# A change to a kernel

A Trainium2 kernel in raw Bass. Each change is traced through the code before it is run; then its result is given, and at the end why.

## The inputs

The reference program's inputs, by name, type and shape:

~~~text
x: float32 [8, 256, 256]
ctx_1024: float32 [8, 120, 256]
L0_attn_Wq: float32 [256, 1024]
L0_attn_Wk: float32 [256, 1024]
L0_attn_Wv: float32 [256, 1024]
L0_attn_Wo: float32 [1024, 256]
L0_attn_bo: float32 [256]
L0_xattn_Wq: float32 [256, 256]
L0_xattn_Wk: float32 [256, 256]
L0_xattn_Wv: float32 [256, 256]
L0_xattn_gru_wih: float32 [768, 256]
L0_xattn_gru_whh: float32 [768, 256]
L0_xattn_gru_bih: float32 [768]
L0_xattn_gru_bhh: float32 [768]
L0_xattn_slot_norm_w: float32 [256]
L0_xattn_input_norm_w: float32 [256]
L0_ffn_gate_w: float32 [256, 8]
L0_ffn_gate_b: float32 [8]
L0_ffn_sh_w1: float32 [256, 1024]
L0_ffn_sh_b1: float32 [1024]
L0_ffn_sh_w2: float32 [1024, 256]
L0_ffn_sh_b2: float32 [256]
L0_ffn_ew1: float32 [8, 256, 1024]
L0_ffn_eb1: float32 [8, 1024]
L0_ffn_ew2: float32 [8, 1024, 256]
L0_ffn_eb2: float32 [8, 256]
~~~

## The kernel

This version passes the check below. Parts that the changes do not touch are left out, as marked.

~~~python
import itertools
from contextlib import ExitStack
import concourse.bass as bass
from concourse import mybir
F32 = mybir.dt.float32
F16 = mybir.dt.float16
BF16 = mybir.dt.bfloat16
U32 = mybir.dt.uint32
I32 = mybir.dt.int32
ALU = mybir.AluOpType
ACT = mybir.ActivationFunctionType
AX = mybir.AxisListType.X
P = 128
WS = 64.0
# ... lines 15 to 17 left out
TOP_EPS = 1e-9
# ... lines 19 to 26 left out
def decoder_layer(nc, a, out):
    PE, SC, VE, PO, SY = nc.tensor, nc.scalar, nc.vector, nc.gpsimd, nc.sync
    NB, S, D = a["x"].shape
# ... lines 30 to 32 left out
    E, _, I = a["L0_ffn_ew1"].shape
    T = NB * S
    NT, DC, IC = T // P, D // P, I // P
# ... lines 36 to 38 left out
    GT = 512
    NG = T // GT
# ... lines 41 to 43 left out
    TG = GT // P
    NTILE = 2 * T // P + E - 1
    SCALE = float(HD) ** -0.5
    XSCALE = float(D) ** -0.5
    top = ExitStack()
    with top:
        def sb(ctx, name, shape, dt=F32):
            return ctx.enter_context(nc.sbuf_tensor(name, shape, dt))
        def sem(name):
            return top.enter_context(nc.semaphore(name))
        ps = top.enter_context(nc.psum_tensor("ps", [P, 8, 512], F32))
        ident = sb(top, "ident", [P, P])
        ones = sb(top, "ones", [P, P])
# ... lines 57 to 65 stand in the diff
        sw = sb(top, "sw", [P, 8 * I], F16)
        piece = sb(top, "piece", [P, 2, I])
        xg = [sb(top, f"xg{u}", [P, D]) for u in range(2)]
        gw = sb(top, "gw", [P, DC, E])
        gwh = [sb(top, f"gw_{i}", [P, DC, E], F16) for i in range(2)]
        gb = sb(top, "gb", [P, E])
        b1s = sb(top, "b1s", [P, IC])
        b1e = sb(top, "b1e", [P, E, IC])
        b2s = sb(top, "b2s", [P, D])
        same_e = sb(top, "same_e", [P, E])
        upto_e = sb(top, "upto_e", [P, E, E])
        iota_r = sb(top, "iota_r", [P, E])
        ramp_i = sb(top, "ramp_i", [P, NTILE], I32)
        st2 = [sb(top, f"st{u}", [P, TG, 6]) for u in range(2)]
        mv2 = [sb(top, f"mv2{u}", [P, TG, 2]) for u in range(2)]
        ve2 = [sb(top, f"ve2{u}", [P, TG]) for u in range(2)]
        rs2 = [sb(top, f"rs2{u}", [P, TG]) for u in range(2)]
        def batch_xT(i, b):
            return xT[:, b * S // GT, i, :, b * S % GT:b * S % GT + S]
        def part(t, at, n, dt=F32):
            v = t if t.dtype == dt else t.bitcast(dt)
            size = 2 if dt == F16 else 4
            return v[:, at // size:at // size + n]
        sw_flat = sw[:, :]
# ... lines 90 to 99 stand in the diff
            PO.memset(ident[:, :], 0.0).then_inc(const_fill, 1)
            PO.wait_ge(const_fill, 1)
            PO.affine_select(out=ident[:, :], in_=ident[:, :], compare_op=ALU.not_equal, fill=1.0, base=0,
                             pattern=[[-1, P]], channel_multiplier=1).then_inc(const_cut, 1)
            PO.memset(mask[:, :], 0.0).then_inc(const_fill, 1)
            PO.memset(ones[:, :], 1.0).then_inc(const_fill, 1)
            PO.memset(powh[:, :], -0.5).then_inc(const_fill, 1)
            PO.wait_ge(const_fill, 4)
            for at in (0, 2 * P):
                PO.affine_select(out=mask[:, at:at + P], in_=mask[:, at:at + P], compare_op=ALU.is_ge, fill=-1e9, base=0,
                                 pattern=[[-1, P]], channel_multiplier=1).then_inc(const_cut, 1)
            PO.memset(zrow[:, :], 0.0).then_inc(const_fill, 1)
            PO.iota(iotai[:, :], pattern=[[-1, E]], base=E, channel_multiplier=0).then_inc(const_fill, 1)
            PO.iota(ramp_i[:, :], pattern=[[1, NTILE]], base=0, channel_multiplier=0).then_inc(const_fill, 1)
        def constants_vector():
            VE.wait_ge(const_fill, 6)
            VE.tensor_copy(iota_r[:, :], iotai[:, :]).then_inc(const_ve, 1)
        bih = sb(top, "bih", [P, 6])
        bhh = sb(top, "bhh", [P, 6])
        nw = sb(top, "nw", [P, 2, DC])
        wn = [part(sw_flat, 6 * I * i, 6 * D).rearrange("p (g n) -> p g n", n=D) for i in range(2)]
        wk, wq = (part(sw_flat, 12 * I + 2 * I * i, DC * D).rearrange("p (c n) -> p c n", c=DC) for i in range(2))
        wv = part(piece_flat, 0, DC * D).rearrange("p (c n) -> p c n", c=DC)
        ctxt = part(slots_flat, 0, NB * D).rearrange("p (b n) -> p b n", b=NB)
        xw_in = sem("xw_in")
        NLOAD = 10
        def context_loads():
# ... lines 127 to 138 left out
            for n, (dst, src) in enumerate(loads):
                SY.dma_start(dst, src, allow_slow_non_contiguous=n >= 6).then_inc(xw_in, 16)
# ... lines 141 to 244 left out
        def context_biases():
            VE.wait_ge(xw_in, 16 * NLOAD)
            VE.tensor_tensor(b_tz[:, :], bih[:, :], bhh[:, :], ALU.add).then_inc(bias_done, 1)
# ... lines 248 to 259 left out
        def context_mean():
            VE.wait_ge(c_sq, NB)
            VE.tensor_scalar(ssc[0:M, :], ssc[0:M, :], 1.0 / D, RMS_EPS, ALU.mult, ALU.add).then_inc(c_eps, 1)
# ... lines 263 to 294 left out
            VE.scalar_tensor_tensor(vw_part(i, 1), ps[0:M, vw_bank(i), 0:3 * P], WS, vw_part(i, 0), ALU.mult,
                                    ALU.subtract).then_inc(vw_lo, 1)
# ... lines 297 to 303 stand in the diff
            pT = sb(c, "pT", [P, 2, 384])
            oT = [sb(c, f"oT{i}", [P, PAIRS, S], F16) for i in range(2)]
# ... lines 306 to 341 left out
            def attention_sync():
# ... lines 343 to 345 left out
                SY.dma_start(xs[:, 0:2, :], xv[:, 0:2, :]).then_inc(x_in[0], 16)
                SY.dma_start(into[WQ], wv["q"]).then_inc(w_in[WQ], 16)
                SY.dma_start(into[WV], wv["v"]).then_inc(w_in[WV], 16)
                SY.dma_start(xs[:, 4:NT, :], xv[:, 4:NT, :]).then_inc(x_in[2], 16)
# ... lines 350 to 356 stand in the diff
                             a["L0_attn_Wk"].rearrange("(c p) n -> p c n", p=P)).then_inc(w_in[WK], 16)
                SC.dma_start(xs[:, 2:4, :], xv[:, 2:4, :]).then_inc(x_in[1], 16)
# ... lines 359 to 361 left out
                SC.dma_start(bo[:, :], bo_row.broadcast_to((P, D))).then_inc(bo_in, 16)
            def attention_pool():
# ... lines 364 to 370 left out
                def add_bias(b):
                    PO.wait_ge(x_turned, b + 1)
                    PO.wait_ge(bo_in, 16)
                    rows = xs[:, 2 * b:2 * b + 2, :]
                    PO.tensor_tensor(rows, rows, bo[:, :].unsqueeze(1).broadcast_to((P, 2, D)),
                                     ALU.add).then_inc(bo_added, 1)
# ... lines 377 to 379 left out
                for j in range(FIRST, LAST + 1):
# ... lines 381 to 384 left out
                    if batch_ending(j - 1) is not None:
                        root(batch_ending(j - 1))
# ... lines 387 to 393 stand in the diff
                    bank = input_bank(b)
                    shares = (b - X_EARLY) * PAIRS // 2 - 5
                    if shares > 0:
                        PE.wait_ge(xw_out, shares)
                    for ch in range(DC):
                        for t in range(S // P):
                            tr = PE.transpose(ps[:, bank, ch * S + t * P:ch * S + t * P + P],
                                              xs[:, 2 * b + t, ch * P:ch * P + P], ident[:, :])
# ... lines 402 to 568 left out
            def attention_vector():
# ... lines 570 to 580 left out
                def masks(m, h):
# ... lines 582 to 587 left out
                    for t in range(2):
                        r = query_tile(t)
                        VE.tensor_tensor_reduce(prob[m % 3][:, h, r], ps[:, 2 + h, r], mask[:, r], -1.0, HIGHEST,
                                                ALU.add, ALU.min, nmx[m % 2][:, h, t:t + 1]).then_inc(masked, 1)
                def reciprocals(m):
# ... lines 593 to 595 left out
                    VE.reciprocal(rden[m % 2][:, :, :], den[m % 2][:, :, :]).then_inc(recip, 1)
# ... lines 597 to 613 left out
                def add_projection(b):
                    rows = xs[:, 2 * b:2 * b + 2, :]
                    VE.wait_ge(bo_added, b + 1)
                    VE.wait_ge(y_mm, SHARES * (b + 1))
                    VE.scalar_tensor_tensor(rows, ps[:, 7, :].rearrange("p (t n) -> p t n", n=D), 1 / WS, rows, ALU.mult,
                                            ALU.add).then_inc(y_added, 1)
                    VE.wait_ge(y_added, b + 1)
                    for t in range(2):
                        VE.bn_stats(bst[:, t, :], xs[:, 2 * b + t, :]).then_inc(y_stat, 1)
# ... lines 623 to 628 left out
                    VE.tensor_scalar(ve[:, :].unsqueeze(2), mv[:, :, 1:2], LN_EPS, None,
                                     ALU.add).then_inc(y_stat, 1)
# ... lines 631 to 687 left out
        tri_made, id_made = sem("tri_made"), sem("id_made")
# ... lines 689 to 692 left out
        s_out, r_line = sem("s_out"), sem("r_line")
# ... lines 694 to 704 left out
        def norm_back(g):
            PE.wait_ge(s_out, 2 * (STEPS - NG + g + 1))
# ... lines 707 to 714 left out
        def norm_sum(g):
            rows = xs[:, g * TG:(g + 1) * TG, :]
            VE.wait_ge(n_back, g + 1)
            VE.tensor_tensor(rows, ps[:, norm_pair(g):norm_pair(g) + 2, :].rearrange("p b (t d) -> p (b t) d", d=D),
                             rows, ALU.add).then_inc(n_sum, 1)
            VE.wait_ge(n_sum, g + 1)
            for t in range(TG):
                VE.bn_stats(st2[g % 2][:, t, :], xs[:, g * TG + t, :]).then_inc(n_stat, 1)
# ... lines 723 to 728 left out
            VE.tensor_scalar(ve2[g % 2][:, :].unsqueeze(2), mv2[g % 2][:, :, 1:2], LN_EPS, None,
                             ALU.add).then_inc(n_stat, 1)
# ... lines 731 to 770 left out
        def norm_logits(g):
            VE.wait_ge(gate_mm, g + 1)
            VE.scalar_tensor_tensor(lg[:, g * TG:(g + 1) * TG, :],
                                    ps[:, norm_pair(g), 0:TG * E].rearrange("p (t e) -> p t e", e=E), 1 / WS,
                                    gb[:, :].unsqueeze(1).broadcast_to((P, TG, E)), ALU.mult,
# ... lines 776 to 783 stand in the diff
            PO.wait_ge(tri_made, 3)
            PO.affine_select(out=tri, in_=tri, compare_op=ALU.is_gt, fill=0.0, base=0, pattern=[[1, P]],
                             channel_multiplier=-1).then_inc(tri_made, 1)
            PO.affine_select(out=lg, in_=lg, compare_op=ALU.not_equal, fill=1.0, base=0, pattern=[[-E, NT], [-1, E]],
                             channel_multiplier=1).then_inc(tri_made, 1)
            PO.affine_select(out=upto_e[:, :, :], in_=upto_e[:, :, :], compare_op=ALU.is_ge, fill=0.0, base=0,
                             pattern=[[1, E], [-1, E]], channel_multiplier=0).then_inc(tri_made, 1)
        def routing_constants_end():
            by_te = "p (t e) -> p t e"
            PO.wait_ge(const_ve, 2)
            PO.tensor_copy(earlier.rearrange(by_te, e=E),
                           same_e[:, :].unsqueeze(1).broadcast_to((P, NT, E))).then_inc(tri_made, 1)
            PO.wait_ge(tri_made, 7)
            PO.affine_select(out=earlier.rearrange(by_te, e=E), in_=earlier.rearrange(by_te, e=E),
# ... lines 798 to 805 stand in the diff
        LODGERS = {LATE + 2: (LATE - 4, LATE - 3), LATE + 4: (LATE - 2, LATE - 1), LATE + 6: (LATE + 3, LATE + 4)}
        def piece_home(q):
            def place_of(w, e):
                return part(w[:, e, :, :].rearrange("p c n -> p (c n)"), 0, I)
# ... lines 810 to 812 left out
            if r < LATE:
                k = r % 6
                return k, (piece[:, k, :] if k < 2 else place_of(e2[k - 2], E - 2) if k < 4 else
                           place_of(e1[k - 4], E - 1))
# ... lines 817 to 822 left out
        def load_piece(q):
# ... lines 824 to 829 left out
            if q == SHARED_PIECES + 2:
                SY.wait_ge(s_out, 2 * STEPS)
            if q == SHARED_PIECES + LATE + 2:
                SY.wait_ge(n_back, NG)
            if q == SHARED_PIECES + LATE + 3:
                SY.wait_ge(r_line, WEIGHED)
            gone = [p for p in range(q) if piece_home(p)[0] == k]
            if gone:
                SY.wait_ge(p_lo, gone[-1] + 1)
            if j < DC:
                SY.dma_start(home, w1.rearrange("(c p) n -> p c n", p=P)[:, j, :]).then_inc(p_in[k], 16)
# ... lines 841 to 861 left out
        with ExitStack() as c:
# ... lines 863 to 894 left out
            def slots_tensor():
# ... lines 896 to 988 left out
                PE.wait_ge(h_out, 2 * NG)
# ... lines 990 to 1028 left out
            def slots_scalar():
# ... lines 1030 to 1056 left out
                def gate_r(n, ch):
# ... lines 1058 to 1061 left out
                    SC.activation(tr_[:, :], ps[:, 0, :], ACT.Tanh, bias=b_tz[:, ch:ch + 1],
                                  scale=0.5 / WS).then_inc(tr_out, 1)
                def gate_z(n, ch):
# ... lines 1065 to 1068 left out
                    SC.activation(tz[:, :], ps[:, 1, :], ACT.Tanh, bias=b_tz[:, DC + ch:DC + ch + 1],
                                  scale=0.5 / WS).then_inc(tz_out, 1)
                def hidden_n(n, ch):
# ... lines 1072 to 1075 left out
                    SC.activation(hn[:, :], ps[:, 2, :], ACT.Identity, bias=bhh[:, 2 * DC + ch:2 * DC + ch + 1],
                                  scale=0.5 / WS).then_inc(hn_out, 1)
# ... lines 1078 to 1122 left out
            def slots_sync():
                SY.dma_start(gw[:, :, :], a["L0_ffn_gate_w"].rearrange("(c p) e -> p c e", p=P)).then_inc(gate_in, 16)
# ... lines 1125 to 1135 left out
            def slots_pool():
# ... lines 1137 to 1141 left out
                def difference(n, ch):
# ... lines 1143 to 1146 left out
                    PO.tensor_tensor(dl[:, :], slots[:, n % NG, ch, :], nn[:, :], ALU.subtract).then_inc(dl_out, 1)
# ... lines 1148 to 1169 left out
            def slots_vector():
                def low_part(n):
                    VE.wait_ge(h_hi, n + 1)
                    if n >= NG:
                        VE.wait_ge(xn_mm, 2 * (n - NG + 1))
                    VE.tensor_tensor(sh[n % NG][1][:, :, :], slots[:, n % NG, :, :], sh[n % NG][0][:, :, :],
                                     ALU.subtract).then_inc(h_lo, 1)
                def mean_square(n):
# ... lines 1178 to 1180 left out
                    VE.tensor_scalar(msq[:, :], ps[:, 6, 0:TG], 1.0 / D, RMS_EPS, ALU.mult, ALU.add).then_inc(r_msq, 1)
# ... lines 1182 to 1192 left out
                def denominators(n):
# ... lines 1194 to 1196 left out
                    VE.reciprocal(grec[0:M, :], gden[0:M, :]).then_inc(g_rec, 1)
                def column_sums(n):
                    VE.wait_ge(cs_mm, n + 1)
                    VE.tensor_scalar(cse[:, :], ps[:, 6, TG:2 * TG], SUM_EPS, None, ALU.add).then_inc(c_eps2, 1)
# ... lines 1201 to 1203 left out
                    VE.reciprocal(crec[:, :], cse[:, :]).then_inc(c_rec, 1)
# ... lines 1205 to 1213 left out
                def candidate(n, ch):
# ... lines 1215 to 1217 left out
                    VE.scalar_tensor_tensor(t1[:, :], tr_[:, :], 1.0, hn[:, :], ALU.add, ALU.mult).then_inc(t1_out, 1)
# ... lines 1219 to 1222 left out
                    VE.scalar_tensor_tensor(t2[:, :], ps[:, 3, :], 1 / WS, t1[:, :], ALU.mult,
                                            ALU.add).then_inc(t2_out, 1)
                def new_slots(n, ch):
# ... lines 1226 to 1228 left out
                    VE.scalar_tensor_tensor(dl[:, :], tz[:, :], 1.0, dl[:, :], ALU.add, ALU.mult).then_inc(u_out, 1)
                    VE.wait_ge(u_out, m + 1)
                    VE.scalar_tensor_tensor(slots[:, n % NG, ch, :], dl[:, :], 0.5, nn[:, :], ALU.mult,
                                            ALU.add).then_inc(s_out, 1)
# ... lines 1233 to 1290 left out
        with ExitStack() as c:
            e1 = [sb(c, f"e1_{i}", [P, E, DC, I], F16) for i in range(2)]
# ... lines 1293 to 1297 left out
            shared = [xT[:, g, :, :, :].rearrange("p i c t -> p (i c t)").bitcast(F32).rearrange(
# ... lines 1299 to 1305 left out
            yo = [part(slots_flat, 4 * D * u, D) for u in range(2)]
# ... lines 1307 to 1309 left out
            def route(*shape):
# ... lines 1311 to 1315 left out
                v = part(e2[half][:, E - 1, :, :].rearrange("p c n -> p (c n)"), 4 * at, n)
                return v if len(shape) == 1 else v.rearrange("p (a b) -> p a b", b=shape[1])
            pe_, w0, w1, d2, hot0, hot1, both, bf = (route(NT, E) for _ in range(8))
            hot = (hot0, hot1)
            cmp1, up8, cmp2 = route(E, NT), route(E, E), route(NTILE, E)
# ... lines 1321 to 1332 stand in the diff
            H_low = [sem("H_low_pool"), sem("H_low_vector")]
            rows_in = [sem(f"rows_in{u}") for u in range(2)]
            rows_out = [sem(f"rows_out{u}") for u in range(2)]
# ... lines 1336 to 1347 stand in the diff
                        return 0
                    m += ahead
                    return min(5 * m // 6 if m <= 12 else 10 + (11 * (m - 12) + 9) // 10, 4 * E)
                return range(before_block(m), before_block(m + 1))
            def tile_rows(i):
# ... lines 1353 to 1365 stand in the diff
                    PO.wait_ge(H_hi, m + 1)
                    if m >= 3:
# ... lines 1368 to 1375 left out
                PO.wait_ge(r_line, ROUTED)
                def scatter(t, k, done):
                    PO.indirect_dma_start(rows_x, bass.IndirectOffsetOnAxis(ap=idx0[:, k, t:t + 1], axis=0),
                                          xs_row[:, t, :], None).then_inc(done, 16)
                parts = (range(FIRST_PART), range(FIRST_PART, NT))
                for n, tiles_in in enumerate(parts):
                    for t in tiles_in:
                        scatter(t, 0, scattered[n])
# ... lines 1384 to 1391 stand in the diff
                def up(m):
                    g, k = m // IC, m % IC
# ... lines 1394 to 1423 left out
                def counts():
                    PE.wait_ge(tri_made, 8)
                    PE.wait_ge(gate_out, NG)
# ... lines 1427 to 1445 left out
            def ffn_scalar():
                SC.wait_ge(b_in, 48)
                SC.wait_ge(s_out, 2 * STEPS)
                for m in range(MS):
# ... lines 1450 to 1453 left out
                    SC.activation(hf[m % 2], ps[:, m % 2, :], ACT.Gelu_apprx_tanh, bias=b1s[:, k:k + 1],
                                  scale=1 / WS).then_inc(H_gelu, 1)
# ... lines 1456 to 1465 left out
                    if m == 10:
                        SC.wait_ge(r_line, 2)
                        SC.activation(pe_, lg, ACT.Exp).then_inc(r_exp, 1)
                        SC.wait_ge(r_line, 7)
                        SC.activation(p2, m2, ACT.Exp).then_inc(r_exp, 1)
# ... lines 1471 to 1475 left out
            def choose_experts():
                favour = iota_r[:, :].unsqueeze(1).broadcast_to((P, NT, E))
                VE.wait_ge(gate_out, NG)
                VE.tensor_reduce(s1, lg, AX, ALU.max).then_inc(r_line, 1)
                VE.wait_ge(r_line, 1)
                VE.tensor_tensor(lg, lg, bc(s1), ALU.subtract).then_inc(r_line, 1)
# ... lines 1482 to 1484 left out
                VE.tensor_reduce(r0, w0, AX, ALU.max).then_inc(r_line, 1)
                VE.wait_ge(r_line, 4)
                VE.tensor_tensor(hot[0], w0, bc(r0), ALU.is_equal).then_inc(r_line, 1)
                VE.wait_ge(r_line, 5)
                VE.scalar_tensor_tensor(d2, hot[0], LOWEST, lg, ALU.mult, ALU.add).then_inc(r_line, 1)
                VE.wait_ge(r_line, 6)
                VE.tensor_reduce(m2, d2, AX, ALU.max).then_inc(r_line, 1)
# ... lines 1492 to 1496 left out
                VE.tensor_reduce(r1, w1, AX, ALU.max).then_inc(r_line, 1)
                VE.wait_ge(r_line, 10)
# ... lines 1499 to 1567 stand in the diff
                    VE.wait_ge(O_mm, m - 2)
                    VE.tensor_tensor(hh[m % 3][1], hf[m % 2], hh[m % 3][0], ALU.subtract).then_inc(H_low[1], 1)
                norm_scale(1)
                for m in range(MS):
# ... lines 1572 to 1587 left out
                        norm_low(3)
# ... lines 1589 to 1598 stand in the diff
                        cut_low(SHARED_PIECES + r)
# ... lines 1600 to 1604 left out
            def experts_sync():
# ... lines 1606 to 1625 stand in the diff
                    skip_runtime_bounds_check_because="a count of at least zero, cut at E - 1 where it is made",
                    bass_reorder=False)
                return list(values)
            def experts_tensor():
# ... lines 1630 to 1652 left out
                def tile_pair(up, e_up, down, e_down):
# ... lines 1654 to 1656 left out
                    if down is not None:
                        PE.wait_ge(U_lo, down + 1)
                        PE.wait_ge(U_hi, down + 1)
                        if down >= 2:
                            PE.wait_ge(D_out, down - 1)
                    if up == 0:
                        PE.wait_ge(H_gelu, MS)
                    if up == 1:
                        PE.wait_ge(O_out, NG - 1)
                    if down == 0:
                        PE.wait_ge(O_out, NG)
# ... lines 1668 to 1681 left out
                PE.wait_ge(r_line, TILES_KNOWN)
# ... lines 1683 to 1697 left out
            def experts_scalar():
# ... lines 1699 to 1703 left out
                def front(i):
                    for q in range(2):
                        z = zf[:, q * GT:(q + 1) * GT]
# ... lines 1707 to 1710 left out
                        SC.wait_ge(D_mm, i - 1)
# ... lines 1712 to 1717 stand in the diff
                front(0)
                turned(2)
                front(1)
# ... lines 1721 to 1728 stand in the diff
                    if i >= 2:
# ... lines 1730 to 1732 left out
                def biased(i, e):
                    u = i % 2
                    for q in range(2):
                        z = zf[:, q * GT:(q + 1) * GT].rearrange("p (k t) -> p k t", k=4)
                        bias = b1e[:, bass.ds(e, 1), 4 * q:4 * q + 4].squeeze(1).unsqueeze(2).broadcast_to((P, 4, P))
# ... lines 1738 to 1740 left out
                        VE.scalar_tensor_tensor(z, ps[:, 2 * u + q, :].rearrange("p (k t) -> p k t", k=4), 1 / WS,
                                                bias, ALU.mult, ALU.add).then_inc(U_bias, 1)
# ... lines 1743 to 1746 left out
                def back(i, e):
# ... lines 1748 to 1751 left out
                    if i >= 2:
                        VE.wait_ge(rows_out[u], 16 * (i // 2))
                    VE.scalar_tensor_tensor(yo[u][:, :], ps[:, 4 + u, 0:D], 1 / WS, b2e[:, bass.ds(e, 1), :].squeeze(1),
                                            ALU.mult, ALU.add).then_inc(D_out, 1)
                VE.wait_ge(r_line, TILES_KNOWN)
                expert = experts_from(mybir.EngineType.DVE, 0)
                turned(0)
# ... lines 1759 to 1770 stand in the diff
                    if i + 2 < NTILE:
                        if (i + 2) % LOADED == 0:
                            expert += experts_from(mybir.EngineType.DVE, i + 2)
                        biased(i + 2, expert[i + 2])
# ... lines 1775 to 1809 stand in the diff
                    if q >= 2:
                        VE.wait_ge(f_shift, q - 1)
                    for t in range(q * CT, (q + 1) * CT):
                        VE.bn_aggr(mv3[:, t % 4, :], st3[:, t % 4, :]).then_inc(f_stat, 1)
                    VE.wait_ge(f_stat, FSTAT * q + 2 * CT)
                    u = slice(q % 2 * CT, q % 2 * CT + CT)
                    VE.tensor_scalar(ve3[:, u, :], mv3[:, u, 1:2], LN_EPS, None, ALU.add).then_inc(f_stat, 1)
                    if q >= 1:
                        shift(q - 1)
                shift(CHUNKS - 1)
            def shift(q):
                u = slice(q % 2 * CT, q % 2 * CT + CT)
                VE.wait_ge(f_rstd, q + 1)
                if q >= 2:
# ... lines 1824 to 1829 stand in the diff
                    PO.wait_ge(f_stat, FSTAT * (q + 1))
                    if q >= 2:
# ... lines 1832 to 1846 stand in the diff
            experts_vector()
# ... lines 1848 to 1872 left out
~~~

## The check

Each version is built for the chip and then run in the instruction-level simulator with its race detector on. The run must end, and the outputs must be finite and agree with the reference within bounds. A version can fail by a data race, a semaphore race, a deadlock, NaN or inf, wrong values, a read of memory that it has not written, or a refusal by the build. The simulator fills memory that was never written with NaN and refuses most reads of bytes that still belong to an earlier tile. The race detector takes semaphore waits and drains, with what follows from them, as order. Queue order serves between TensorE's matmuls and transposes, except in the row-tile case below; on another engine it does not order a compute instruction's write after an earlier compute instruction's read, whatever the distance. It also counts as data races, when nothing orders them, two engines on one PSUM bank and 32-partition quadrant, reads included; two matmuls from different row tiles of one tiling mode into one bank and quadrant; and two Pool instructions in which different Q7 cores both read or both write the same 16 partitions, the cores being counted from each operand's start partition. A wait on an engine's compute instruction covers its earlier compute instructions. Most reads of SBUF or PSUM bytes last written under another tensor's name are refused, padding included.

## Change 1, to the kernel above

~~~diff
--- before.py
+++ after.py
@@ -57,9 +57,8 @@
         mask = sb(top, "mask", [P, 3 * P])
         powh = sb(top, "powh", [P, 8])
         iotai = sb(top, "iotai", [P, E], I32)
-        xs_row = sb(top, "xs_row", [P, NT, D + 1])
+        xs_row = sb(top, "xs_row", [P, NT, D + 2])
         xs = xs_row[:, :, 0:D]
-        row_id = sb(top, "row_id", [P, 2, NT])
         dst = sb(top, "dst", [P, NTILE], I32)
         xT = sb(top, "xT", [P, NG, 2, DC, GT], F16)
         slots = sb(top, "slots", [P, NG, DC, GT])
@@ -90,10 +89,10 @@
         piece_flat = piece[:, :, :].rearrange("p k n -> p (k n)")
         slots_flat = slots[:, :, :, :].rearrange("p g c t -> p (g c t)")
         idx0 = sb(top, "idx0", [P, 2, NT], I32)
-        top_w = sb(top, "top_w", [P, 2, NT])
+        top_w = sb(top, "top_w", [P, NT])
         tile_e = sb(top, "tile_e", [P, NTILE], I32)
-        rows_x = nc.dram_tensor("rows_x", [NTILE * P, D + 1], F32, kind="Internal").ap()
-        back_y = nc.dram_tensor("back_y", [1 + 2 * T, D], F32, kind="Internal").ap()
+        rows_x = nc.dram_tensor("rows_x", [NTILE * P, D + 2], F32, kind="Internal").ap()
+        back_y = nc.dram_tensor("back_y", [1 + T, D], F32, kind="Internal").ap()
         const_fill, const_cut, const_ve = sem("const_fill"), sem("const_cut"), sem("const_ve")
         zeroed = sem("zeroed")
         def constants_pool():
@@ -297,7 +296,7 @@
         with ExitStack() as c:
             wo = [sb(c, f"wo{i}", [P, PAIRS, D], F16) for i in range(2)]
             bo = sb(c, "bo", [P, D])
-            zrow = sb(c, "zrow", [P, D + 1])
+            zrow = sb(c, "zrow", [P, D + 2])
             qk = [sb(c, f"qk{i}", [P, 2, S]) for i in range(2)]
             v_sb = [sb(c, f"v{i}", [P, S // P, 2, P]) for i in range(2)]
             prob = [sb(c, f"prob{i}", [P, 2, 384]) for i in range(3)]
@@ -350,7 +349,8 @@
                 context_loads()
                 SY.wait_ge(const_fill, 6)
                 SY.dma_start(rows_x.rearrange("(t p) d -> p t d", p=P),
-                             zrow[:, :].unsqueeze(1).broadcast_to((P, NTILE, D + 1))).then_inc(zeroed, 16)
+                             zrow[:, :].unsqueeze(1).broadcast_to((P, NTILE, D + 2))).then_inc(zeroed, 16)
+                SY.dma_start(back_y[0:1, :], zrow[0:1, 0:D]).then_inc(zeroed, 16)
             def attention_loads():
                 xv = a["x"].rearrange("b (t p) d -> p (b t) d", p=P)
                 SC.dma_start(wst[WK][:, :].rearrange("p (c n) -> p c n", c=DC),
@@ -387,7 +387,7 @@
                     if j == 17:
                         context_root()
                 root(NB - 1)
-                PO.wait_ge(zeroed, 16)
+                PO.wait_ge(zeroed, 32)
             def attention_tensor():
                 def turn_inputs(b):
                     PE.wait_ge(x_in[min(b, 2)], 16)
@@ -776,8 +776,7 @@
                                     ALU.add).then_inc(gate_out, 1)
         def routing_constants():
             by_te = "p (t e) -> p t e"
-            for k in range(2):
-                PO.iota(idx0[:, k, :], pattern=[[P, NT]], base=1 + k * T, channel_multiplier=1).then_inc(id_made, 1)
+            PO.iota(idx0[:, 0, :], pattern=[[P, NT]], base=1, channel_multiplier=1).then_inc(id_made, 1)
             PO.memset(mask[:, 0:P], 1.0).then_inc(tri_made, 1)
             PO.memset(mask[:, 2 * P:3 * P], 0.0).then_inc(tri_made, 1)
             PO.memset(upto_e[:, :, :], 1.0).then_inc(tri_made, 1)
@@ -798,8 +797,7 @@
                              compare_op=ALU.is_gt, fill=0.0, base=0, pattern=[[E, NT], [0, E]],
                              channel_multiplier=-1).then_inc(tri_made, 1)
         def routing_constants_vector():
-            VE.wait_ge(id_made, 2)
-            VE.tensor_copy(row_id[:, :, :], idx0[:, :, :]).then_inc(id_made, 1)
+            VE.wait_ge(id_made, 1)
             VE.tensor_copy(xs_row[:, :, D:D + 1], idx0[:, 0, :].unsqueeze(2)).then_inc(id_made, 1)
             VE.wait_ge(tri_made, 5)
             VE.tensor_reduce(same_e[:, :], lg.rearrange("p t e -> p e t"), AX, ALU.add).then_inc(const_ve, 1)
@@ -1321,12 +1319,12 @@
             s1, s2, m2, p2, r0, r1 = (route(NT) for _ in range(6))
             slot = route(2, NT)
             total, tiles, ends, first = (route(E) for _ in range(4))
-            dst_f = mask[:, 0:NTILE]
+            dst_f = mask[:, 0:2 * NTILE].rearrange("p (t k) -> p t k", k=2)
             te_f, steps128, ramp, cnt = route(NTILE), route(NT), route(NTILE), route(1)
             r_exp, count_mm, count_out = (sem(k) for k in ("r_exp", "count_mm", "count_out"))
             b2e_in = sem("b2e_in")
             scattered = [sem(k) for k in ("scattered0a", "scattered0b", "scattered1")]
-            dst_in, dst_made = sem("dst_in"), sem("dst_made")
+            dst_in, dst_made, based, weighed = sem("dst_in"), sem("dst_made"), sem("based"), sem("weighed")
             FIRST_PART = 12
             H_mm, H_gelu, H_hi, O_mm, O_out, O_sum = (
                 sem(k) for k in ("H_mm", "H_gelu", "H_hi", "O_mm", "O_out", "O_sum"))
@@ -1336,12 +1334,12 @@
             g_turned2, g_hi, g_lo = sem("g_turned2"), sem("g_hi"), sem("g_lo")
             U_mm, U_bias, U_gelu, U_hi, U_lo, D_mm, D_out = (
                 sem(k) for k in ("U_mm", "U_bias", "U_gelu", "U_hi", "U_lo", "D_mm", "D_out"))
-            gathered = [sem(f"gathered{q}") for q in range(5)]
-            mixed, f_stat, f_rstd, f_shift, f_norm, stored = (
-                sem(k) for k in ("mixed", "f_stat", "f_rstd", "f_shift", "f_norm", "stored"))
+            gathered = [sem(f"gathered{q}") for q in range(NT // 2)]
+            f_stat, f_rstd, f_shift, f_norm, stored = (
+                sem(k) for k in ("f_stat", "f_rstd", "f_shift", "f_norm", "stored"))
             MS = NG * IC
             POOL_LOW = 13
-            ROUTED = 25
+            ROUTED = 32
             def pieces_at(m, ahead):
                 def before_block(m):
                     if m == 0:
@@ -1353,13 +1351,19 @@
                 return rows_x[i * P:(i + 1) * P, 0:D]
             def low_made(m):
                 return (H_low[0], m + 1) if m < POOL_LOW else (H_low[1], m + 1 - POOL_LOW)
+            def store_base(g):
+                SY.wait_ge(O_sum, g + 1)
+                SY.dma_start(back_y[1 + g * GT:1 + (g + 1) * GT, :].rearrange("(t p) d -> p t d", p=P),
+                             shared[g]).then_inc(based, 16)
             def ffn_sync():
                 for q in range(SHARED_PIECES + 2, LAST_PIECE + 1):
                     load_piece(q)
                 SY.wait_ge(scattered[2], 16 * NT)
                 for i in range(2):
                     SY.dma_start(xg[i][:, :], tile_rows(i)).then_inc(rows_in[i], 16)
-                SY.dma_start(dst_f.unsqueeze(2), rows_x.rearrange("(t p) d -> p t d", p=P)[:, :, D:D + 1],
+                for g in range(NG - 1):
+                    store_base(g)
+                SY.dma_start(dst_f, rows_x.rearrange("(t p) d -> p t d", p=P)[:, :, D:D + 2],
                              allow_slow_non_contiguous=True).then_inc(dst_in, 16)
             def ffn_pool():
                 def hidden_low(m):
@@ -1384,8 +1388,8 @@
                 for n, tiles_in in enumerate(parts):
                     rows = slice(tiles_in[0], tiles_in[-1] + 1)
                     PO.wait_ge(scattered[n], 16 * len(tiles_in))
-                    PO.tensor_copy(xs_row[:, rows, D:D + 1], row_id[:, 1, rows].unsqueeze(2)).then_inc(id_made, 1)
-                    PO.wait_ge(id_made, 5 + n)
+                    PO.tensor_copy(xs_row[:, rows, D + 1:D + 2], top_w[:, rows].unsqueeze(2)).then_inc(id_made, 1)
+                    PO.wait_ge(id_made, 3 + n)
                     for t in tiles_in:
                         scatter(t, 1, scattered[2])
             def ffn_tensor():
@@ -1499,69 +1503,72 @@
                 VE.tensor_tensor(hot[1], w1, bc(r1), ALU.is_equal).then_inc(r_line, 1)
                 VE.wait_ge(r_line, 11)
                 VE.tensor_tensor(both, hot[0], hot[1], ALU.add).then_inc(r_line, 1)
+            def weigh_choices():
+                VE.wait_ge(r_exp, 2)
+                VE.tensor_reduce(s1, pe_, AX, ALU.add).then_inc(r_line, 1)
+                VE.wait_ge(r_line, 13)
+                VE.reciprocal(s2, s1).then_inc(r_line, 1)
+                VE.wait_ge(r_line, 14)
+                VE.tensor_tensor(p2, p2, s2, ALU.mult).then_inc(r_line, 1)
+                VE.wait_ge(r_line, 15)
+                VE.scalar_tensor_tensor(s1, p2, TOP_EPS, s2, ALU.add, ALU.add).then_inc(r_line, 1)
+                VE.wait_ge(r_line, 16)
+                VE.reciprocal(r0, s1).then_inc(r_line, 1)
+                VE.wait_ge(r_line, 17)
+                VE.tensor_tensor(xs_row[:, :, D + 1], s2, r0, ALU.mult).then_inc(r_line, 1)
+                VE.tensor_tensor(top_w[:, :], p2, r0, ALU.mult).then_inc(r_line, 1)
             def place_rows():
                 VE.wait_ge(count_mm, 1)
                 VE.tensor_copy(cnt, ps[:, 7, 0:1]).then_inc(count_out, 1)
                 VE.tensor_copy(ramp, ramp_i[:, :]).then_inc(r_line, 1)
-                VE.wait_ge(r_line, 13)
+                VE.wait_ge(r_line, 20)
                 VE.tensor_scalar(steps128, ramp[:, 0:NT], float(P), None, ALU.mult).then_inc(r_line, 1)
-                VE.wait_ge(r_line, 14)
+                VE.wait_ge(r_line, 21)
                 VE.wait_ge(count_mm, 2)
                 VE.tensor_tensor(cmp1, ps[:, 7, E:2 * E].unsqueeze(2).broadcast_to((P, E, NT)),
                                  steps128.unsqueeze(1).broadcast_to((P, E, NT)), ALU.is_gt).then_inc(r_line, 1)
-                VE.wait_ge(r_line, 15)
+                VE.wait_ge(r_line, 22)
                 VE.tensor_reduce(tiles, cmp1, AX, ALU.add).then_inc(r_line, 1)
-                VE.wait_ge(r_line, 16)
+                VE.wait_ge(r_line, 23)
                 VE.tensor_tensor(up8, upto_e[:, :, :], tiles.unsqueeze(1).broadcast_to((P, E, E)),
                                  ALU.mult).then_inc(r_line, 1)
-                VE.wait_ge(r_line, 17)
+                VE.wait_ge(r_line, 24)
                 VE.tensor_reduce(ends, up8, AX, ALU.add).then_inc(r_line, 1)
-                VE.wait_ge(r_line, 18)
+                VE.wait_ge(r_line, 25)
                 VE.tensor_tensor(first, ends, tiles, ALU.subtract).then_inc(r_line, 1)
-                VE.wait_ge(r_line, 19)
+                VE.wait_ge(r_line, 26)
                 VE.scalar_tensor_tensor(bf, first.unsqueeze(1).broadcast_to((P, NT, E)), float(P),
                                         ps[:, 6, 0:P].rearrange("p (t e) -> p t e", e=E), ALU.mult,
                                         ALU.add).then_inc(r_line, 1)
-                VE.wait_ge(r_line, 20)
+                VE.wait_ge(r_line, 27)
                 VE.tensor_tensor(w0, hot[0], bf, ALU.mult).then_inc(r_line, 1)
                 VE.tensor_tensor(w1, hot[1], bf, ALU.mult).then_inc(r_line, 1)
-                VE.wait_ge(r_line, 22)
+                VE.wait_ge(r_line, 29)
                 VE.tensor_reduce(slot[:, 0, :], w0, AX, ALU.add).then_inc(r_line, 1)
                 VE.tensor_reduce(slot[:, 1, :], w1, AX, ALU.add).then_inc(r_line, 1)
-                VE.wait_ge(r_line, 24)
+                VE.wait_ge(r_line, 31)
                 VE.tensor_copy(idx0[:, :, :], slot).then_inc(r_line, 1)
                 VE.tensor_tensor(cmp2, bc(ramp, E), ends.unsqueeze(1).broadcast_to((P, NTILE, E)),
                                  ALU.is_ge).then_inc(r_line, 1)
-                assert ROUTED == 25
-            def weigh_choices():
-                VE.wait_ge(r_line, 26)
+                assert ROUTED == 32
+            def name_tiles():
+                VE.wait_ge(r_line, 33)
                 VE.tensor_reduce(te_f, cmp2, AX, ALU.add).then_inc(r_line, 1)
-                VE.wait_ge(r_exp, 2)
-                VE.tensor_reduce(s1, pe_, AX, ALU.add).then_inc(r_line, 1)
-                VE.wait_ge(r_line, 28)
+                VE.wait_ge(r_line, 34)
                 VE.tensor_scalar(te_f, te_f, float(E - 1), None, ALU.min).then_inc(r_line, 1)
-                VE.reciprocal(s2, s1).then_inc(r_line, 1)
-                VE.wait_ge(r_line, 30)
+                VE.wait_ge(r_line, 35)
                 VE.tensor_copy(tile_e[:, :], te_f).then_inc(r_line, 1)
-                VE.tensor_tensor(p2, p2, s2, ALU.mult).then_inc(r_line, 1)
-                VE.wait_ge(r_line, 32)
-                VE.scalar_tensor_tensor(s1, p2, TOP_EPS, s2, ALU.add, ALU.add).then_inc(r_line, 1)
-                VE.wait_ge(r_line, 33)
-                VE.reciprocal(r0, s1).then_inc(r_line, 1)
-                VE.wait_ge(r_line, 34)
-                VE.tensor_tensor(top_w[:, 0, :], s2, r0, ALU.mult).then_inc(r_line, 1)
-                VE.tensor_tensor(top_w[:, 1, :], p2, r0, ALU.mult).then_inc(r_line, 1)
             def shared_out(g):
                 VE.wait_ge(b_in, 48)
                 VE.wait_ge(O_mm, (g + 1) * IC)
                 VE.scalar_tensor_tensor(
                     shared[g], ps[:, 2 + 2 * (g % 2):4 + 2 * (g % 2), :].rearrange("p b (t d) -> p (b t) d", d=D),
                     1 / WS, b2s[:, :].unsqueeze(1).broadcast_to((P, TG, D)), ALU.mult, ALU.add).then_inc(O_out, 1)
-            def shared_sum(g):
-                rows = xs[:, g * TG:(g + 1) * TG, :]
-                VE.wait_ge(scattered[2], 16 * NT)
+            BASE_AT = (14, 20, 27)
+            def shared_base(g):
                 VE.wait_ge(O_out, g + 1)
-                VE.scalar_tensor_tensor(rows, rows, 2.0, shared[g], ALU.mult, ALU.add).then_inc(O_sum, 1)
+                VE.scalar_tensor_tensor(shared[g], xs[:, g * TG:(g + 1) * TG, :], 2.0, shared[g], ALU.mult,
+                                        ALU.add).then_inc(O_sum, 1)
             def ffn_vector():
                 def hidden_low(m):
                     VE.wait_ge(H_hi, m + 1)
@@ -1589,10 +1596,13 @@
                     if m == 9:
                         norm_logits(3)
                         choose_experts()
+                        weigh_choices()
                     if m == 11:
                         place_rows()
                     if m == 12:
-                        weigh_choices()
+                        name_tiles()
+                    if m in BASE_AT:
+                        shared_base(BASE_AT.index(m))
                     if m % IC == 1 and m > IC:
                         shared_out(m // IC - 1)
                     for r in pieces_at(m, 0):
@@ -1606,20 +1616,21 @@
                 SY.wait_ge(O_mm, MS)
                 SY.dma_start(b2e, a["L0_ffn_eb2"].rearrange("(o e) d -> o e d", o=1).broadcast_to(
                     (P, E, D))).then_inc(b2e_in, 16)
+                store_base(NG - 1)
                 for i in range(2, NTILE):
                     SY.wait_ge(g_turned2, i - 1)
                     SY.dma_start(xg[i % 2][:, :], tile_rows(i)).then_inc(rows_in[i % 2], 16)
             def experts_pool():
                 PO.wait_ge(dst_made, 1)
+                PO.wait_ge(based, 16 * NG)
                 for i in range(NTILE):
-                    PO.wait_ge(D_out, i + 1)
+                    PO.wait_ge(weighed, i + 1)
                     if i >= 1:
                         PO.wait_ge(rows_out[(i - 1) % 2], 16 * ((i - 1) // 2 + 1))
                     PO.indirect_dma_start(back_y, bass.IndirectOffsetOnAxis(ap=dst[:, i:i + 1], axis=0), yo[i % 2],
-                                          None).then_inc(rows_out[i % 2], 16)
+                                          None, compute_op=ALU.add).then_inc(rows_out[i % 2], 16)
             LOADED = 16
-            TILES_KNOWN = 31
-            SUM_AT = (4, 8, 12, 16)
+            TILES_KNOWN = 36
             def experts_from(engine, i):
                 _, values = nc.values_load_multi_w_load_instructions(
                     tile_e[0:1, i:min(i + LOADED, NTILE)], engines=(engine,), min_val=0, max_val=E - 1,
@@ -1712,6 +1723,11 @@
                     if i == 0:
                         SC.wait_ge(H_mm, MS)
                     SC.copy(he[i % 2][0], zf.rearrange("p (k t) -> p k t", k=IC)).then_inc(U_hi, 1)
+                def weigh(i):
+                    SC.wait_ge(D_out, i + 1)
+                    if i == 0:
+                        SC.wait_ge(dst_in, 16)
+                    SC.activation(yo[i % 2], yo[i % 2], ACT.Identity, scale=dst_f[:, i, 1:2]).then_inc(weighed, 1)
                 SC.wait_ge(p_lo, SHARED_PIECES + 4 * E)
                 turned(0)
                 turned(1)
@@ -1721,8 +1737,11 @@
                 for i in range(NTILE):
                     if i + 3 < NTILE:
                         turned(i + 3)
+                    if i >= 1:
+                        weigh(i - 1)
                     if i + 2 < NTILE:
                         front(i + 2)
+                weigh(NTILE - 1)
             def experts_vector():
                 def turned(i):
                     VE.wait_ge(g_hi, i + 1)
@@ -1759,12 +1778,13 @@
                 turned(1)
                 shared_out(NG - 1)
                 VE.wait_ge(dst_in, 16)
-                VE.tensor_copy(dst[:, :], dst_f).then_inc(dst_made, 1)
+                VE.tensor_copy(dst[:, :], dst_f[:, :, 0]).then_inc(dst_made, 1)
                 for i in range(2):
                     biased(i, expert[i])
                     hidden_low(i)
                     if i == 0:
                         turned(2)
+                        shared_base(NG - 1)
                 for i in range(NTILE):
                     if i + 3 < NTILE:
                         turned(i + 3)
@@ -1775,35 +1795,24 @@
                     back(i, expert[i])
                     if i + 2 < NTILE:
                         hidden_low(i + 2)
-                    if i in SUM_AT:
-                        shared_sum(SUM_AT.index(i))
             CT = 2
             CHUNKS = NT // CT
-            FSTAT = 2 * CT + 1
-            LOADS = (0, 1, 2, 4, 6)
-            got = part(e1[0][:, :, :, :].rearrange("p e c n -> p (e c n)"), 0, 2 * NT * D).rearrange(
-                "p (t k d) -> p t k d", k=2, d=D)
+            def combine_load(engine, q):
+                rows = back_y[1 + q * CT * P:1 + (q + 1) * CT * P, :].rearrange("(t p) d -> p t d", p=P)
+                engine.dma_start(xs[:, q * CT:(q + 1) * CT, :], rows).then_inc(gathered[q], 16)
             def combine_sync():
                 SY.wait_ge(rows_out[0], 16 * ((NTILE + 1) // 2))
                 SY.wait_ge(rows_out[1], 16 * (NTILE // 2))
-                for n, q in enumerate(LOADS):
-                    end = NT if n == len(LOADS) - 1 else LOADS[n + 1] * CT
-                    for k in range(2):
-                        rows = back_y[1 + k * T + q * CT * P:1 + k * T + end * P, :]
-                        SY.dma_start(got[:, q * CT:end, k, :],
-                                     rows.rearrange("(t p) d -> p t d", p=P)).then_inc(gathered[n], 16)
+                for q in range(0, CHUNKS, 2):
+                    combine_load(SY, q)
+                ov = out.rearrange("b (t p) d -> p (b t) d", p=P)
+                for q in range(CHUNKS):
+                    SY.wait_ge(f_norm, CT * (q + 1))
+                    SY.dma_start(ov[:, q * CT:(q + 1) * CT, :], xs[:, q * CT:(q + 1) * CT, :]).then_inc(stored, 16)
+                SY.wait_ge(stored, 16 * CHUNKS)
             def combine_vector():
-                VE.wait_ge(O_sum, NG)
                 for q in range(CHUNKS):
-                    if q in LOADS:
-                        VE.wait_ge(gathered[LOADS.index(q)], 32)
-                    for k in range(2):
-                        if k == 1:
-                            VE.wait_ge(mixed, CT * (2 * q + 1))
-                        for t in range(q * CT, (q + 1) * CT):
-                            VE.scalar_tensor_tensor(xs[:, t, :], got[:, t, k, :], top_w[:, k, t:t + 1], xs[:, t, :],
-                                                    ALU.mult, ALU.add).then_inc(mixed, 1)
-                    VE.wait_ge(mixed, 2 * CT * (q + 1))
+                    VE.wait_ge(gathered[q], 16)
                     for t in range(q * CT, (q + 1) * CT):
                         VE.bn_stats(st3[:, t % 4, :], xs[:, t, :]).then_inc(f_stat, 1)
                     VE.wait_ge(f_stat, FSTAT * q + CT)
@@ -1824,6 +1833,7 @@
                     VE.wait_ge(f_norm, CT * (q - 1))
                 VE.scalar_tensor_tensor(sh3[:, u, :], mv3[:, u, 0:1], -1.0, rs3[:, u, :], ALU.mult,
                                         ALU.mult).then_inc(f_shift, 1)
+            FSTAT = 2 * CT + 1
             def combine_pool():
                 for q in range(CHUNKS):
                     u = slice(q % 2 * CT, q % 2 * CT + CT)
@@ -1832,15 +1842,15 @@
                         PO.wait_ge(f_norm, CT * (q - 1))
                     PO.tensor_tensor(rs3[:, u, 0], ve3[:, u, 0], powh[:, 0:CT], ALU.pow).then_inc(f_rstd, 1)
             def combine_scalar():
-                ov = out.rearrange("b (t p) d -> p (b t) d", p=P)
+                SC.wait_ge(rows_out[0], 16 * ((NTILE + 1) // 2))
+                SC.wait_ge(rows_out[1], 16 * (NTILE // 2))
+                for q in range(1, CHUNKS, 2):
+                    combine_load(SC, q)
                 for q in range(CHUNKS):
                     SC.wait_ge(f_shift, q + 1)
                     for t in range(q * CT, (q + 1) * CT):
                         SC.activation(xs[:, t, :], xs[:, t, :], ACT.Identity, bias=sh3[:, t % 4, 0:1],
                                       scale=rs3[:, t % 4, 0:1]).then_inc(f_norm, 1)
-                    SC.wait_ge(f_norm, CT * (q + 1))
-                    SC.dma_start(ov[:, q * CT:(q + 1) * CT, :], xs[:, q * CT:(q + 1) * CT, :]).then_inc(stored, 16)
-                SC.wait_ge(stored, 16 * CHUNKS)
             experts_sync()
             experts_tensor()
             experts_scalar()
~~~

### Trace

1. The diff, hunk by hunk.
- `xs_row`, `zrow` and `rows_x` become D+2 wide. `row_id` goes, `top_w` becomes [P, NT], and `back_y` shrinks to 1+T rows.
- SY zeroes row 0 of `back_y`, and Pool waits `zeroed` 32.
- `id_made` has one iota and one Vector copy fewer before the scatters.
- `dst_f` becomes (t, k) pairs in `mask`. New semaphores are `based`, `weighed` and three more in `gathered`. `ROUTED` is 32.
- `store_base(g)` is added on SY: three calls in `ffn_sync` and one in `experts_sync`.
- Pool copies `top_w` into column D+1 between the two scatters.
- `weigh_choices` moves to m == 9, and `r_line` is renumbered.
- `shared_base(g)` replaces `shared_sum`, at m = 14, 20, 27 and once in `experts_vector`.
- The Pool scatter into `back_y` now adds. SC gets `weigh(i)`.
- The combine loads straight into `xs`, and SY stores.

2. Sizes. Gate columns TG*E and chunk lists fit NT = 16, NG = 4, E = 8, D = 256, giving NTILE = 39. `dst_f` takes 78 of the 384 columns of `mask`. `shared[g]` is 4096 bytes, 1024 fp32, which equals TG*D. The SBUF growth is a few hundred bytes against removed tiles, so it is small.

3. `id_made`: iota 1, Vector `xs_row` copy 2, Pool copies 3 and 4. The waits `3 + n` give 3 and 4. `VE.wait_ge(id_made, 1)` covers the iota. `idx0[:, 1, :]` has no early writer now, but `tensor_copy(idx0[:, :, :], slot)` fills it before the scatters, and its inc is `r_line` 32 = `ROUTED`. Closed.

4. `r_line`: choose ends at 12. Weigh gives 13, 14, 15, 16, 17, then 18 and 19. Place: ramp 20, steps 21, cmp1 22, tiles 23, up8 24, ends 25, first 26, bf 27, w0 and w1 29, slots 31, idx0 32, cmp2 33. Name: 34, 35, 36. `TILES_KNOWN` = 36 matches. `WEIGHED` is defined in left-out lines; the total before the change was also 36, so a value up to that is still reached.

5. Does `VE.wait_ge(r_exp, 2)` inside m == 9 stop the machine? SC raises `r_exp` in its m == 10 trip, after `r_line` 2 and 7, both already issued by `choose_experts`. Getting SC to m == 10 needs `up(10)`; the low parts for m < 13 are Pool's. Some of the weight-piece waits on this path are left out; nothing printed makes a cycle. Left open at low weight.

6. Accumulation. The Trainium skill's DMA page says that an accumulating DMA comes from GpSimd, that another write to the same bytes beside it can be lost, and that indices must be unique. Pool issues it and waits `rows_out[(i-1)%2]` first, so i = 1 waits 16 and i = 2 waits 16 on the other semaphore. A tile holds one expert, so token ids are distinct. Only pad id 0 repeats; its weight is zero and row 0 is never loaded. Base rows are ordered by `PO.wait_ge(based, 16 * NG)` = 64, the total of four DMAs. Closed.

7. Early bases. `shared_out(0)`, `(1)`, `(2)` run at m = 9, 17, 25, and `shared_base` at 14, 20, 27 waits `O_out` 1, 2, 3. SY issues tile loads 0 and 1, then waits `O_sum` 1, 2, 3, then issues the `dst_in` load. Vector reaches those at m = 27 without needing `dst_in`. No cycle.

8. Last base. What has to happen before `O_sum` reaches 4? On Vector the order is:
- `VE.wait_ge(dst_in, 16)` and the `dst` copy;
- `biased(0)`, `hidden_low(0)`;
- `turned(2)`, which starts with `VE.wait_ge(g_hi, i + 1)`, so `g_hi` >= 3;
- only then `shared_base(NG-1)`, which raises `O_sum` to 4.

9. What does `g_hi` 3 need? It is the third tile's high part. SC makes it in its `turned(2)` from the transposed rows of tile 2. The lines of the inc and of PE's `rows_in` wait are left out, but counts are one per tile by `i + 1`. `xg` has two buffers, so tile 2 lives in `xg[0]`, which `ffn_sync` filled with tile 0 only. Its rows arrive only by the `experts_sync` loop at i = 2.

10. When does SY issue that load? `experts_sync` reads: wait `O_mm` MS, load `b2e`, then `store_base(NG - 1)`, then `for i in range(2, NTILE)`. `store_base(3)` opens with `SY.wait_ge(O_sum, 4)`. The SY sequencer sits in that wait, so the i = 2 DMA is never issued and `rows_in[0]` stays at 16.

11. Can any path get round it? `O_sum` is raised only by `shared_base`: three at m = 14, 20, 27, the fourth behind Vector's `turned(2)`. Tile loads for `xg` after the first two are issued only by SY. The cycle is Vector `turned(2)` → `g_hi` 3 → SC and PE on tile 2 → `rows_in[0]` 32 → SY past `O_sum` 4 → Vector past `turned(2)`. No timing opens it.

12. Remaining places. `weigh(i)` scales `yo[i % 2]` in place after `D_out` i+1 and `dst_in`, with fp32 SBUF operands on ScalarE, which is legal. `back(i)` reuses `yo[u]` after `rows_out[u]` 16*(i//2). The combine loads write `xs` after all of `rows_out`, which follows `based` and so the base's reads of `xs`. These close.

13. Weighing. Counts, accumulation order and weights close. The cycle of steps 8 to 11 is met on every schedule, before the first `back_y` scatter, which itself needs `based` 64. The forecast is a hang; the doubt lies only in the unprinted `g_hi` and `rows_in` lines.

Verdict before the run: it deadlocks (chance of passing: 6 in 100).

### Result

The version deadlocked.

~~~text
DeadlockException: Deadlock detected!
simulate(): machine quiescent with 5 timeline(s) still parked — deadlock:
  Core 0: SP waits for DVE, DVE waits for ACT, ACT waits for PE, PE waits for SP.
  Core 0: SP is stuck at I-10885 (DMACopy, kernel.py:1356): O_sum (Sem223) is 3 and must be >= 4. DVE I-21087 (TensorScalarPtr, kernel.py:1570) would add 1, but comes 2 instructions after I-21084, where DVE is stuck.
  Core 0: DVE is stuck at I-21084 (EventSemaphore, just before kernel.py:1750): g_hi (Sem231) is 2 and must be >= 3. ACT I-20569 (TensorCopy, kernel.py:1714) would add 1, but comes 1 instruction after I-20568, where ACT is stuck; 36 more instructions would add to it.
  Core 0: ACT is stuck at I-20568 (EventSemaphore, just before kernel.py:1714): g_turned2 (Sem230) is 2 and must be >= 3. PE I-11366 (Matmult, kernel.py:1649) would add 1, but comes 2 instructions after I-11364, where PE is stuck; 36 more instructions would add to it.
  Core 0: PE is stuck at I-11364 (EventSemaphore, just before kernel.py:1649): rows_in0 (Sem226) is 16 and must be >= 32. SP I-10887 (DMACopy, kernel.py:1622) would add 16, but comes 1 instruction after I-10885, where SP is stuck; 18 more instructions would add to it.
  Core 0: PL is stuck at I-22434 (EventSemaphore, just before kernel.py:1630): based (Sem216) is 48 and must be >= 64. SP I-10885 (DMACopy, kernel.py:1356) would add 16, but SP is stuck at it.
~~~

## Trying a fix

Step 10 found the fault. SP stands in `store_base(NG - 1)` at `O_sum` 3 of 4, DVE in `turned(2)` at `g_hi` 2 of 3, ACT at `g_turned2` 2 of 3, PE at `rows_in0` 16 of 32. The repair must raise `O_sum` ahead of `turned(2)`.

~~~diff
--- before.py
+++ after.py
@@ -1784,6 +1784,6 @@
                     hidden_low(i)
                     if i == 0:
+                        shared_base(NG - 1)
                         turned(2)
-                        shared_base(NG - 1)
                 for i in range(NTILE):
                     if i + 3 < NTILE:
~~~

The last base now needs only `O_out` NG, which `shared_out(NG - 1)` raised earlier on the same engine. DVE had already passed `biased(0, ...)` and `hidden_low(0)` when it stuck, so `O_sum` 4 becomes reachable, SY issues tile 2's load and `based` can reach 64. No count or space changes. The risk is what the hang hid: the accumulating scatters, `weigh` and the new combine have not run yet. Chance of passing: 82 in 100.

The patched version stopped with an error in the simulator.

~~~text
ValueError: indirect scatter repeats destination indices within one instruction (index: positions) {0: [28, 29, 30, 31, 32, 33, 34, 35, 36, 37, 38, 39, 40, 41, 42, 43, 44, 45, 46, 47, 48, 49, 50, 51, 52, 53, 54, 55, 56, 57, 58, 59, 60, 61, 62, 63, 64, 65, 66, 67, 68, 69, 70, 71, 72, 73, 74, 75, 76, 77, 78, 79, 80, 81, 82, 83, 84, 85, 86, 87, 88, 89, 90, 91, 92, 93, 94, 95, 96, 97, 98, 99, 100, 101, 102, 103, 104, 105, 106, 107, 108, 109, 110, 111, 112, 113, 114, 115, 116, 117, 118, 119, 120, 121, 122, 123, 124, 125, 126, 127]} with compute_op=add: trn2 combines the initial value with ONE of those positions' data, not all of them; destination indices must be unique within an indirect DMA
~~~

### A second try, on top of the first

The first fault is gone: the cycle no longer stops the run, and a fault that it hid shows. Only one printed scatter has `compute_op=ALU.add`, Pool's into `back_y`. The message names index 0 at positions 28 to 127 of one instruction. Every unfilled row of `rows_x` keeps the 0 that `zrow` put in column D, so `dst_f[:, :, 0]` sends all of a tile's padding to row 0. Step 6 excused this for the zero weight, but accumulate indices must be unique whatever the addends; `compute_op` set it off. A repair has to give each padding partition its own initialised row. Putting `1 + T + p` into `zrow` column D does so at the source, since row `t * P + p` comes from partition p; `back_y` then needs P more rows, zeroed beforehand. Token indices stay.

~~~diff
--- before.py
+++ after.py
@@ -93,5 +93,5 @@
         tile_e = sb(top, "tile_e", [P, NTILE], I32)
         rows_x = nc.dram_tensor("rows_x", [NTILE * P, D + 2], F32, kind="Internal").ap()
-        back_y = nc.dram_tensor("back_y", [1 + T, D], F32, kind="Internal").ap()
+        back_y = nc.dram_tensor("back_y", [1 + T + P, D], F32, kind="Internal").ap()
         const_fill, const_cut, const_ve = sem("const_fill"), sem("const_cut"), sem("const_ve")
         zeroed = sem("zeroed")
@@ -111,4 +111,7 @@
             PO.iota(iotai[:, :], pattern=[[-1, E]], base=E, channel_multiplier=0).then_inc(const_fill, 1)
             PO.iota(ramp_i[:, :], pattern=[[1, NTILE]], base=0, channel_multiplier=0).then_inc(const_fill, 1)
+            PO.iota(dst[:, 0:1], pattern=[[1, 1]], base=1 + T, channel_multiplier=1).then_inc(const_fill, 1)
+            PO.wait_ge(const_fill, 8)
+            PO.tensor_copy(zrow[:, D:D + 1], dst[:, 0:1]).then_inc(const_fill, 1)
         def constants_vector():
             VE.wait_ge(const_fill, 6)
@@ -348,8 +351,8 @@
                 SY.dma_start(xs[:, 4:NT, :], xv[:, 4:NT, :]).then_inc(x_in[2], 16)
                 context_loads()
-                SY.wait_ge(const_fill, 6)
+                SY.wait_ge(const_fill, 9)
                 SY.dma_start(rows_x.rearrange("(t p) d -> p t d", p=P),
                              zrow[:, :].unsqueeze(1).broadcast_to((P, NTILE, D + 2))).then_inc(zeroed, 16)
-                SY.dma_start(back_y[0:1, :], zrow[0:1, 0:D]).then_inc(zeroed, 16)
+                SY.dma_start(back_y[1 + T:1 + T + P, :], zrow[:, 0:D]).then_inc(zeroed, 16)
             def attention_loads():
                 xv = a["x"].rearrange("b (t p) d -> p (b t) d", p=P)
~~~

Within a tile the padding indices differ by partition and lie above all token indices, so no index repeats. They stay exact in fp32, and their rows are zeroed before `zeroed` reaches 32. The fills of `const_fill` count 7, then 8 for the iota and 9 for the copy. `dst` is free until after `dst_in`. Risks are the int32 to fp32 copy on Pool, a left-out use of `zrow`, and the combine, which may not have run yet. Chance of passing: 80 in 100.

The patched version passed the check.

The pass confirms distinct padding indices, and with them the accumulating scatter, `weigh` and the combine; it was not run on a chip. The second patch's hunks were tested only together. It cures the fault, at the cost of `P` more rows in `back_y`, two more Pool fills before the zeroing, and an unused row 0. The first try's "must raise `O_sum` ahead of `turned(2)`" is false: issuing tile 2's load before `store_base(NG - 1)` also breaks the cycle. The second try's "has to give each padding partition its own initialised row" is too strong as well: since the padding adds zero, distinct token rows that the tile does not otherwise name would also keep the indices unique.

## Why change 1 failed

An engine's later instructions are not issued while it waits; that rule comes from the code and the message. Before the change SY's tile loop waited for `g_turned2` alone, and Vector's sums, inside its own tile loop, waited only for `scattered[2]` and `O_out`, so no load stood behind a wait for `O_sum` and there was no cycle.

A chip would hang too: the Trainium skill's page on debugging hangs lists an unsatisfiable set of semaphore waits as a usual cause. That is not run on hardware.

The second rule is in the Trainium skill's DMA page: destination indices must be unique within one indirect DMA, and with accumulate-add a repeated row keeps the initial value plus exactly one addend. The change made the scatter into `back_y` accumulate while padding still shared index 0. Before it, the scatter was a plain write and row 0 was never loaded, so for the outputs it did not matter which padding row landed. Row 0 was still never loaded afterwards and the added values were zeros, so the outputs did not depend on the repeat; the simulator refuses it whatever the addends are.

The trace in hindsight. Steps 8 to 11 decided the first run. Step 13's `based` 64 also matches, stuck at 48.

Step 2 is false in "The SBUF growth is a few hundred bytes": `xs_row` grows 64 bytes and `zrow` 4 per partition, while `row_id` frees 128 and `top_w` 64, a net fall of 124.

Step 6 names the rule that indices must be unique and then closes the case although "pad id 0 repeats". Zero weight and an unread row keep the values right, but do not make the indices unique. The first fault hid this: Pool stood before its first scatter into `back_y`, so only the run after the first patch reached it.

Step 9 rested on the left-out line that raises `g_hi` and PE's left-out `rows_in` wait. The message confirms both and adds the `g_turned2` link between them. Step 5's doubt is settled as no hang: Vector got past m == 9. The weights and the combine of step 12 passed in the patched version.

To carry over. When a blocking store is put ahead of a load loop on one queue, follow the increment it waits for back through every engine, and check that none of them needs a load issued later on that same queue. When a scatter is made to accumulate, check that the indices within each DMA are unique, padding included, even where the padding adds zero; an index may come again in a later DMA that waits for the earlier one.
